# A change to a kernel

A Trainium2 kernel in raw Bass. Each change is traced through the code before it is run; then its result is given, and at the end why.

## The inputs

The reference program's inputs, by name, type and shape:

~~~text
L0_attn_x: float32 [8, 256, 128]
L0_attn_wq: float32 [1024, 128]
L0_attn_w_kv_down: float32 [64, 128]
L0_attn_w_k_up: float32 [1024, 64]
L0_attn_w_v_up: float32 [1024, 64]
L0_attn_wo: float32 [128, 1024]
L0_ffn_gate_w: float32 [128, 8]
L0_ffn_gate_b: float32 [8]
L0_ffn_w1: float32 [8, 128, 512]
L0_ffn_b1: float32 [8, 512]
L0_ffn_w2: float32 [8, 512, 128]
L0_ffn_b2: float32 [8, 128]
~~~

## The kernel

This version passes the check below. Parts that the changes do not touch are left out, as marked.

~~~python
from contextlib import ExitStack
import numpy as np
import concourse.bass as bass
from concourse import mybir
F32 = mybir.dt.float32
F32R = mybir.dt.float32r
BF16 = mybir.dt.bfloat16
I32 = mybir.dt.int32
U32 = mybir.dt.uint32
ALU = mybir.AluOpType
ACT = mybir.ActivationFunctionType
X_AXIS = mybir.AxisListType.X
P = 128
B, S, C = 8, 256, 128
NT = B * S // P
TPB = S // P
H, HD = 16, 64
HALF = HD // 2
LAT = 64
NG = 4
HPG = H // NG
NP = H // 2
NI = 2 * NG
E, FF = 8, 512
FB = FF // P
TOP_K = 2
NR = NT + E - 2
B1W = E * FF // P
BW = B1W + E * C // P
LN_EPS = 1e-5
NEG = -1e30
SW = P + S
def host_constants():
    f = np.float32
    inv = (f(1.0) / f(10000.0) ** (np.arange(0, HD, 2, dtype=f) / f(HD))).astype(f)
    ang = np.arange(S, dtype=f)[None, :] * np.tile(inv, HPG)[:, None]
# ... lines 37 to 49 left out
def wait(eng, s, v):
    if not isinstance(v, int) or v > 0:
        eng.wait_ge(s, v)
def build(nc, x, wqT, w_down, w_downT, w_kupT, w_vup, woT, gate_w, gate_b, w1, b1, w2, b2,
          c_rot, c_ident, c_mask, c_before, c_expert, c_excl, c_incl, c_tile, out):
    with ExitStack() as ctx:
        def sb(name, shape, dt=F32):
            return ctx.enter_context(nc.sbuf_tensor(name, shape, dt))
        def sem(name):
            return ctx.enter_context(nc.semaphore(name))
        bank = [ctx.enter_context(nc.psum_tensor(f"bank{i}", [P, 512], F32)) for i in range(8)]
        s_bank, t_bank, j_bank, o_bank, y_bank = bank[0:2], bank[2:4], bank[4:6], bank[6], bank[7]
        sorted_x = nc.dram_tensor("sorted_x", [NR * P, C], F32).ap()
        sorted_g = nc.dram_tensor("sorted_g", [NR * P, C], F32).ap()
        ident = sb("ident", [P, P])
        mask = sb("mask", [P, SW])
        x_sb = sb("x_sb", [P, NT, C])
        xn = sb("xn", [P, NT, C])
        gate = xn
        xnT_h = sb("xnT_h", [P, NT * P], F32R)
        xnT_l = sb("xnT_l", [P, NT * P], F32R)
        rot = sb("rot", [P, 2, 2 * S])
# ... lines 72 to 76 left out
        lat_all = sb("lat_all", [P, 2, NT, LAT], F32R)
# ... lines 78 to 83 left out
        b2_sb = sb("b2_sb", [3, E * C], BF16)
        rot_out = sb("rot_out", [P, 2, 2, 2 * S])
        staged = sb("staged", [P, 2, 2, 2, S])
        qk_sb = sb("qk_sb", [P, 2, NP, S])
        masked = sb("masked", [P, 2, SW])
        negmax = sb("negmax", [P, 2, 2])
        rowsum = sb("rowsum", [P, 2, 2])
        rden = sb("rden", [P, 2, 2])
        pexp = sb("pexp", [P, 2, SW])
        probs = sb("probs", [P, 2, SW])
        probsT = sb("probsT", [P, 2, 2, SW], F32R)
        lat = sb("lat", [P, 2, 2, 3 * LAT], F32R)
        ctxT = sb("ctxT", [P, NP, S])
        y_keep = sb("y_keep", [P, 4, C])
        gated = sb("gated", [P, 2, C])
        res = sb("res", [P, 2, C])
        def start_tensors():
            with ExitStack() as ph:
                t = {}
                for name, shape, dt in (
                        ("wq_in", [P, H * HD], F32), ("wdn", [LAT, C], F32), ("wdnT", [C, LAT], F32),
                        ("wdnT_h", [C, LAT], F32R), ("wdnT_l", [C, LAT], F32R),
                        ("wkup", [LAT, H * HD], F32), ("wv_sb", [P, NP, LAT], F32), ("wo_sb", [P, NP, C], F32),
                        ("gw", [C, E], F32), ("gw_h", [C, E], F32R), ("gw_l", [C, E], F32R), ("gb", [P, E], F32),
                        ("cex", [P, NT, E], F32), ("cexcl", [P, E, E], F32), ("cincl", [P, E, E], F32),
                        ("ctile", [1, NR, E], F32), ("cbef", [P, P], F32), ("cbef16", [P, P], BF16),
                        ("halfneg", [P, NT], F32), ("zeros", [P, C], F32),
                        ("st6", [P, NT, 6], F32), ("mv", [P, NT, 2], F32), ("veps", [P, NT], F32),
                        ("rstd", [P, NT], F32), ("lg", [P, NT, E], F32), ("top", [P, NT, E], F32),
                        ("topi", [P, NT, E], U32), ("topf", [P, NT, 2], F32), ("estar", [P, NT], F32),
                        ("hot", [P, NT, E], F32), ("hot16", [P, NT, E], BF16), ("cnt_i", [P, E], I32),
                        ("tiles_i", [P, E], I32), ("tiles_f", [P, E], F32), ("prod", [P, 2, E, E], F32),
                        ("excl", [P, E], F32), ("incl", [P, E], F32), ("base", [P, E], F32),
                        ("rank", [P, NT, E], F32), ("rank2", [P, NT, E], F32), ("posf", [P, NT], F32),
                        ("cmp", [1, NR, E], F32), ("tef", [1, NR], F32),
                        ("bias_in", [P, BW], F32), ("bias_rest", [P, 2, BW], F32), ("bias_parts", [P, 3, BW], BF16)):
                    t[name] = ph.enter_context(nc.sbuf_tensor(name, shape, dt))
                return t
        T = start_tensors()
# ... lines 123 to 163 left out
        proj_done = sem("proj_done")
        rope_done = sem("rope_done")
        staged_ready = sem("staged_ready")
# ... lines 167 to 170 left out
        rden_ready = sem("rden_ready")
        probs_ready = sem("probs_ready")
# ... lines 173 to 175 left out
        pv_done = sem("pv_done")
        ctx_ready = sem("ctx_ready")
        lat_ready = sem("lat_ready")
        y_done = sem("y_done")
        y_read = sem("y_read")
        res_ready = sem("res_ready")
        out_done = sem("out_done")
# ... lines 183 to 191 left out
        e_done = sem("e_done")
        z_ready = sem("z_ready")
        g_ready = sem("g_ready")
        g_out = sem("g_out")
        g_in = sem("g_in")
        NC_IN = 7
        rows = (slice(0, P), slice(P, SW))
        def program(eng, start, body, experts):
            start()
            body(0, False)
            experts()
            body(1, False)
            with eng.Fori(2, B - 1) as b:
                body(b, False)
            body(B - 1, True)
        def over_tile_pairs(eng, pair):
            pair(0)
            with eng.Fori(1, NR // 2) as m:
                pair(2 * m)
        def early(b):
            return isinstance(b, int) and b < 2
        block = ctx.enter_context(nc.Block())
        @block.sync
        def _(sp):
            def place(b, g):
                sp.wait_ge(staged_ready, NI * b + 2 * g + 2)
                sp.sem_inc(store_turn, 1)
                wait(sp, scores_done, H * b + HPG * (g + 1) - H)
                for hh in range(HPG):
                    for half in range(2):
                        to = HD * (hh % 2) + HALF * half
                        sp.dma_start(qk_sb[to:to + HALF, :, 2 * g + hh // 2, :],
                                     staged[HALF * hh:HALF * (hh + 1), g % 2, half]).then_inc(qk_in[g], 16)
            def start():
                sp.sem_inc(out_done, 16)
                xv = x.rearrange("b (n p) c -> p (b n) c", p=P)
                def rows_in(q):
                    n = slice(q * NT // 4, (q + 1) * NT // 4)
                    sp.dma_start(x_sb[:, n, :], xv[:, n, :]).then_inc(x_in[q], 16)
                rows_in(0)
                sp.dma_start(T["wdn"][:], w_down).then_inc(wk_in, 16)
                sp.dma_start(T["wkup"][:], w_kupT).then_inc(wk_in, 16)
                sp.dma_start(T["wq_in"][:], wqT).then_inc(wq_in, 16)
                sp.dma_start(ident[:], c_ident).then_inc(id_in, 16)
                sp.dma_start(rot[:], c_rot).then_inc(m_in, 16)
                for q in range(1, 4):
                    rows_in(q)
# ... lines 239 to 257 left out
                for i in range(3):
                    sp.dma_start(b1_sb[i:i + 1, :].rearrange("a (p f) -> a p f", f=B1W),
                                 T["bias_parts"][:, i, 0:B1W]).then_inc(fb_spread, 16)
                    sp.dma_start(b2_sb[i:i + 1, :].rearrange("a (p f) -> a p f", p=P),
                                 T["bias_parts"][:, i, B1W:BW]).then_inc(fb_spread, 16)
            def store(b):
                ov = out.rearrange("b (n p) c -> b p n c", p=P)[bass.ds(b, 1)].rearrange("a p n c -> (a p) n c")
                sp.dma_start(ov, res[:]).then_inc(out_done, 16)
            def body(b, last):
                if not last:
                    for g in range(NG):
                        place(b + 1, g)
                if not early(b):
                    sp.wait_ge(res_ready, b - 1)
                    sp.sem_inc(store_turn, 1)
                    store(b)
                if last:
                    for k in range(2):
                        sp.wait_ge(res_ready, B - 1 + k)
                        store(k)
            def experts():
                sp.wait_ge(scattered, 16 * NT)
                def pair(j):
                    for i in range(2):
                        wait(sp, xsT_done, j + i - 1)
                        sp.dma_start(xs[:, i, :], sorted_x[bass.ds((j + i) * P, P), :]).then_inc(xs_in[i], 16)
                over_tile_pairs(sp, pair)
                for q in range(2):
                    n = slice(q * NR // 2, (q + 1) * NR // 2)
                    sp.wait_ge(g_ready, q + 1)
                    sp.dma_start(sorted_g.rearrange("(j p) c -> p j c", p=P)[:, n, :], z[:, n, :]).then_inc(g_out, 16)
            program(sp, start, body, experts)
            sp.wait_ge(out_done, 16 * B + 16)
        @block.gpsimd
        def _(pool):
            def rotated(b, n):
                pool.wait_ge(rope_done, NI * b + n + 1)
                g = n // 2
                if g >= 2:
                    pool.wait_ge(qk_in[g - 2], 128 * b + 128)
                else:
                    wait(pool, qk_in[g + 2], 128 * b)
                pool.tensor_tensor(staged[:, g % 2, :, n % 2, :], rot_out[:, n % 2, :, 0:S], rot_out[:, n % 2, :, S:2 * S],
                                   op=ALU.add).then_inc(staged_ready, 1)
            def scale(b, h):
                pool.wait_ge(rden_ready, H * b + h + 1)
                wait(pool, probsT_done, H * b + h - 1)
                pool.sem_inc(scale_turn, 1)
                for i, c in enumerate(rows):
                    m = pool.tensor_scalar(probs[:, h % 2, c], pexp[:, h % 2, c], rden[:, h % 2, i:i + 1], 1.0,
                                           ALU.mult, ALU.mult)
                m.then_inc(probs_ready, 1)
            def scatter(n):
                if n == 0:
                    pool.wait_ge(zero_out, 16)
                    pool.wait_ge(pos_ready, 1)
                pool.indirect_dma_start(
                    out=sorted_x, out_offset=bass.IndirectOffsetOnAxis(ap=pos[:, n:n + 1], axis=0),
                    in_=xn[:, n, :], in_offset=None).then_inc(scattered, 16)
            def gather(n):
                if n == 0:
                    pool.wait_ge(scattered, 16 * NT)
                    pool.wait_ge(g_out, 32)
                pool.indirect_dma_start(
                    out=gate[:, n, :], out_offset=None, in_=sorted_g,
                    in_offset=bass.IndirectOffsetOnAxis(ap=pos[:, n:n + 1], axis=0)).then_inc(g_in, 16)
            def start():
                pool.memset(T["zeros"][:], 0.0).then_inc(zero_ready, 1)
                pool.memset(mask[:, P:2 * P], 0.0)
                pool.memset(lat[:].bitcast(F32), 0.0)
                pool.memset(T["halfneg"][:], -0.5).then_inc(zero_ready, 1)
                pool.wait_ge(zero_ready, 2)
                for q in range(4):
                    n = slice(q * NT // 4, (q + 1) * NT // 4)
                    pool.wait_ge(var_ready, q + 1)
                    pool.tensor_tensor(T["rstd"][:, n], T["veps"][:, n], T["halfneg"][:, n],
                                       op=ALU.pow).then_inc(rstd_ready, 1)
                    if q < 2:
                        for n in (2 * q, 2 * q + 1):
                            rotated(0, n)
                for n in range(4, NI):
                    rotated(0, n)
            def body(b, last):
                for h in range(H):
                    if not early(b):
                        if h + 1 < H:
                            scale(b, h + 1)
                        elif not last:
                            scale(b + 1, 0)
                    elif h == H - 1 and b == 1:
                        scale(2, 0)
                    if h % 2 == 0 and h > 0 and not last:
                        rotated(b + 1, h // 2 - 1)
                    if early(b) and h >= 4:
                        for n in ((2 * h - 8, 2 * h - 7) if h < 8 else (h,)):
                            (scatter, gather)[b](n)
                if not last:
                    rotated(b + 1, NI - 1)
            program(pool, start, body, lambda: None)
        @block.vector
        def _(dve):
            step = [0]
            def then(ins):
                step[0] += 1
                ins.then_inc(dve_step, 1)
                dve.wait_ge(dve_step, step[0])
            def rotate(b, n):
                dve.wait_ge(proj_done, NI * b + n + 1)
                wait(dve, staged_ready, NI * b + n - 1)
                for r in range(2):
                    m = dve.tensor_tensor(rot_out[:, n % 2, r, :], j_bank[n % 2][:], rot[:, r, :], op=ALU.mult)
                m.then_inc(rope_done, 1)
            def row_max(b, h):
                for i, c in enumerate(rows):
                    t = dve.tensor_tensor_reduce(masked[:, h % 2, c], s_bank[h % 2][:, c], mask[:, c], -1.0, -NEG * 1e8,
                                                 ALU.add, ALU.min, negmax[:, h % 2, i:i + 1])
                t.then_inc(masked_ready, 1)
            def denominators(b, h, ahead=True):
                dve.wait_ge(exp_done, H * b + h + 1)
                if ahead:
                    dve.wait_ge(scores_done, H * b + h + 3)
                dve.reciprocal(rden[:, h % 2, :], rowsum[:, h % 2, :]).then_inc(rden_ready, 1)
            def scale(b, h):
                dve.wait_ge(rden_ready, H * b + h + 1)
                wait(dve, probsT_done, H * b + h - 1)
                for i, c in enumerate(rows):
                    m = dve.tensor_scalar(probs[:, h % 2, c], pexp[:, h % 2, c], rden[:, h % 2, i:i + 1], None, ALU.mult)
                m.then_inc(probs_ready, 1)
            def probs_low(b, h):
                dve.wait_ge(probsT_high, H * b + h + 1)
                dve.tensor_tensor(probsT[:, h % 2, 1, :], t_bank[h % 2][:, 0:SW], probsT[:, h % 2, 0, :].bitcast(F32),
                                  op=ALU.subtract).then_inc(probsT_ready, 1)
            def stats(q):
                dve.wait_ge(x_in[q], 16)
                n4 = range(q * NT // 4, (q + 1) * NT // 4)
                for n in n4:
                    last = dve.bn_stats(T["st6"][:, n, :], x_sb[:, n, :])
                then(last)
                for n in n4:
                    last = dve.bn_aggr(T["mv"][:, n, :], T["st6"][:, n, :])
                then(last)
                n = slice(q * NT // 4, (q + 1) * NT // 4)
                dve.tensor_scalar(T["veps"][:, n], T["mv"][:, n, 1], LN_EPS, None, ALU.add).then_inc(var_ready, 1)
            def normalise(q):
                dve.wait_ge(rstd_ready, q + 1)
                for n in range(q * NT // 4, (q + 1) * NT // 4):
                    dve.tensor_scalar(xn[:, n, :], x_sb[:, n, :], T["mv"][:, n, 0:1], T["rstd"][:, n:n + 1],
                                      ALU.subtract, ALU.mult).then_inc(xn_ready, 1)
            def turned_low(q):
                dve.wait_ge(xT_high, q + 1)
                c = slice(q * 512, (q + 1) * 512)
                dve.tensor_tensor(xnT_l[:, c], bank[q][:], xnT_h[:, c].bitcast(F32), op=ALU.subtract).then_inc(xT_low, 1)
# ... lines 410 to 427 left out
            def route_place():
# ... lines 429 to 446 left out
                then(dve.tensor_reduce(T["tef"][:], T["cmp"][:], X_AXIS, ALU.add))
                dve.tensor_scalar(tile_e[:], T["tef"][:], float(E - 1), None, ALU.min).then_inc(tile_ready, 1)
            def split_biases():
                parts, rest = T["bias_parts"], T["bias_rest"]
# ... lines 451 to 456 left out
            def start():
                def weight_low(n, lo, hi, whole, k):
                    dve.wait_ge(wsplit_high, n + 1)
                    dve.scalar_tensor_tensor(out=lo, in0=whole, scalar=k, in1=hi.bitcast(F32), op0=ALU.mult,
                                             op1=ALU.subtract).then_inc(wsplit_low, 1)
                dve.memset(ones16[:], 1.0).then_inc(hot_ready, 1)
                stats(0)
                normalise(0)
                weight_low(0, wq_l[:], wq_h[:], T["wq_in"][:], HD ** -0.5)
                for q in range(2):
                    dve.wait_ge(wk_high, q + 1)
                    c = slice(q * 512, (q + 1) * 512)
                    dve.tensor_tensor(wk_l[:, c], bank[4 + q][:], wk_h[:, c].bitcast(F32),
                                      op=ALU.subtract).then_inc(wk_low, 1)
                turned_low(0)
                dve.wait_ge(m_in, 48)
                for n in range(2):
                    rotate(0, n)
                for q in range(1, 4):
                    stats(q)
                    normalise(q)
                    for n in (2 * q, 2 * q + 1):
                        rotate(0, n)
                    turned_low(q)
                weight_low(1, T["wdnT_l"][:], T["wdnT_h"][:], T["wdnT"][:], 1.0)
                weight_low(2, T["gw_l"][:], T["gw_h"][:], T["gw"][:], 1.0)
                for q in range(2):
                    dve.wait_ge(lat_high, q + 1)
                    n = slice(q * NT // 2, (q + 1) * NT // 2)
                    dve.tensor_tensor(lat_all[:, 1, n, :], bank[2 + q][:].rearrange("p (n l) -> p n l", l=LAT),
                                      lat_all[:, 0, n, :].bitcast(F32), op=ALU.subtract).then_inc(lat_low, 1)
                dve.wait_ge(zero_ready, 2)
                for h in range(3):
                    dve.wait_ge(scores_done, h + 1)
                    if h == 2:
                        dve.wait_ge(exp_done, 1)
                    row_max(0, h)
                dve.wait_ge(c_in, 16 * NC_IN)
                dve.tensor_copy(T["cbef16"][:], T["cbef"][:]).then_inc(hot_ready, 1)
                denominators(0, 0, ahead=False)
                scale(0, 0)
            def body(b, last):
                for h in range(H):
                    if h + 1 < H:
                        denominators(b, h + 1, ahead=(h + 3 < H or not last))
                    elif not last:
                        denominators(b + 1, 0)
                    if h + 3 < H:
                        row_max(b, h + 3)
                    elif not last:
                        row_max(b + 1, h + 3 - H)
                    if early(b) and (h + 1 < H or b == 0):
                        scale(b + (h + 1) // H, (h + 1) % H)
                    if h == 0:
                        wait(dve, pv_done, H * b)
                        dve.tensor_copy(lat[:, :, :, LAT:2 * LAT],
                                        lat_all[:, :, bass.ds(2 * b, 2), :].bitcast(F32)).then_inc(lat_ready, 1)
                    probs_low(b, h)
                    if h % 2 == 0 and h > 0 and not last:
                        rotate(b + 1, h // 2 - 1)
                    if isinstance(b, int) and b == 0 and h < 4:
                        (route_top, route_index, split_biases, route_place)[h]()
                if not last:
                    rotate(b + 1, NI - 1)
                dve.wait_ge(y_done, b + 1)
                if early(b):
                    dve.tensor_copy(y_keep[:, 2 * b:2 * b + 2, :].rearrange("p n c -> p (n c)"),
                                    y_bank[:, 0:2 * C]).then_inc(y_read, 1)
                else:
                    dve.wait_ge(g_in, 16 * NT)
                    dve.wait_ge(out_done, 16 * b - 16)
                    dve.tensor_tensor(gated[:].rearrange("p n c -> p (n c)"), y_bank[:, 0:2 * C],
                                      gate[:, bass.ds(2 * b, 2), :].rearrange("p n c -> p (n c)"),
                                      op=ALU.mult).then_inc(y_read, 1)
                    dve.wait_ge(y_read, b + 1)
                    dve.tensor_tensor(res[:], gated[:], x_sb[:, bass.ds(2 * b, 2), :], op=ALU.add).then_inc(res_ready, 1)
                if last:
                    for k in range(2):
                        dve.tensor_tensor(y_keep[:, 2 * k:2 * k + 2, :], y_keep[:, 2 * k:2 * k + 2, :],
                                          gate[:, 2 * k:2 * k + 2, :], op=ALU.mult).then_inc(y_read, 1)
                        dve.wait_ge(y_read, B + k + 1)
                        dve.wait_ge(out_done, 16 * (B - 1 + k))
                        dve.tensor_tensor(res[:], y_keep[:, 2 * k:2 * k + 2, :], x_sb[:, 2 * k:2 * k + 2, :],
                                          op=ALU.add).then_inc(res_ready, 1)
            def experts():
                def pair(j):
                    dve.wait_ge(xsT_done, j + 2)
                    wait(dve, h_done, j)
                    dve.tensor_copy(xsT[:].rearrange("p i n -> p (i n)"), bank[0][:, 0:2 * P]).then_inc(xsT_ready, 2)
                    for i in range(2):
                        dve.wait_ge(hidT_done, j + i + 1)
                        wait(dve, e_done, j + i - 1)
                        dve.tensor_copy(hidT[:, i].rearrange("p k n -> p (k n)"), t_bank[i][:]).then_inc(hidT_ready, 1)
                    for i in range(2):
                        dve.wait_ge(e_done, j + i + 1)
                        dve.tensor_scalar(z[:, bass.ds(j + i, 1), :].rearrange("p a c -> p (a c)"), bank[6 + i][:, 0:C],
                                          float(TOP_K), None, ALU.mult).then_inc(z_ready, 1)
                over_tile_pairs(dve, pair)
            program(dve, start, body, experts)
        @block.scalar
        def _(act):
            def exponentials(b, h):
                act.wait_ge(masked_ready, H * b + h + 1)
                wait(act, probs_ready, H * b + h - 1)
                for i, c in enumerate(rows):
                    e = act.activation(pexp[:, h % 2, c], masked[:, h % 2, c], ACT.Exp, bias=negmax[:, h % 2, i:i + 1],
                                       scale=-1.0, accum_out=rowsum[:, h % 2, i:i + 1])
                e.then_inc(exp_done, 1)
            def probs_high(b, h):
                act.wait_ge(probsT_done, H * b + h + 1)
                wait(act, pv_done, H * b + h - 1)
                act.copy(probsT[:, h % 2, 0, :], t_bank[h % 2][:, 0:SW]).then_inc(probsT_high, 1)
            def ctx_out(b, p):
                act.wait_ge(pv_done, H * b + 2 * p + 2)
                if p == 0:
                    wait(act, y_done, b)
                act.copy(ctxT[:, p, :], o_bank[:, 0:S]).then_inc(ctx_ready, 1)
            def start():
                act.wait_ge(wq_in, 16)
                act.mul(wq_h[:], T["wq_in"][:], HD ** -0.5).then_inc(wsplit_high, 1)
                act.wait_ge(wk_done, 1)
                for q in range(2):
                    act.copy(wk_h[:, q * 512:(q + 1) * 512], bank[4 + q][:]).then_inc(wk_high, 1)
                for q in range(4):
                    act.wait_ge(xT_done, q + 1)
                    act.copy(xnT_h[:, q * 512:(q + 1) * 512], bank[q][:]).then_inc(xT_high, 1)
                act.wait_ge(w_in, 48)
                act.copy(T["wdnT_h"][:], T["wdnT"][:]).then_inc(wsplit_high, 1)
                act.wait_ge(c_in, 16 * NC_IN)
                act.copy(T["gw_h"][:], T["gw"][:]).then_inc(wsplit_high, 1)
                act.wait_ge(vo_done, 1)
                for q in range(2):
                    act.copy(vo_sb[:, 4 * q:4 * q + 4, :].rearrange("p n c -> p (n c)"), bank[6 + q][:]).then_inc(vo_ready, 1)
                for q in range(2):
                    act.wait_ge(lat_done, q + 1)
                    n = slice(q * NT // 2, (q + 1) * NT // 2)
                    act.copy(lat_all[:, 0, n, :], bank[2 + q][:].rearrange("p (n l) -> p n l", l=LAT)).then_inc(lat_high, 1)
                for h in range(2):
                    exponentials(0, h)
            def body(b, last):
                for h in range(H):
                    if h + 2 < H:
                        exponentials(b, h + 2)
                    elif not last:
                        exponentials(b + 1, h + 2 - H)
                    probs_high(b, h)
                    if h % 2 == 0 and h > 0:
                        ctx_out(b, h // 2 - 1)
                ctx_out(b, NP - 1)
            def experts():
                def pair(j):
                    for i in range(2):
                        act.wait_ge(h_done, j + i + 1)
                        wait(act, hidT_done, j + i - 1)
                        act.activation(hid[:, i, :], j_bank[i][:], ACT.Gelu).then_inc(hid_ready, 1)
                over_tile_pairs(act, pair)
                for q in range(2):
                    n = slice(q * NR // 2, (q + 1) * NR // 2)
                    act.wait_ge(z_ready, (q + 1) * NR // 2)
                    act.activation(z[:, n, :], z[:, n, :], ACT.Silu).then_inc(g_ready, 1)
            program(act, start, body, experts)
        @block.tensor
        def _(pe):
            def split_matmul(o, lhs, rhs, start=True, stop=True):
                (lh, ll), (rh, rl) = lhs, rhs
                pe.matmul(o, lh, rh, start=start, stop=False)
                pe.matmul(o, lh, rl, start=False, stop=False)
                return pe.matmul(o, ll, rh, start=False, stop=stop)
            def project(b, n):
                g, w = n // 2, ((wq_h, wq_l), (wk_h, wk_l))[n % 2]
                wait(pe, rope_done, NI * b + n - 1)
                for half in range(2):
                    c = slice((2 * g + half) * P, (2 * g + half + 1) * P)
                    m = split_matmul(j_bank[n % 2][:, half * S:(half + 1) * S], [v[:, c] for v in w],
                                     [v[:, bass.ds(b * S, S)] for v in (xnT_h, xnT_l)])
                m.then_inc(proj_done, 1)
            def scores(b, h):
                r, p = slice(HD * (h % 2), HD * (h % 2) + HD), h // 2
                if h % HPG == 0:
                    pe.wait_ge(qk_in[h // HPG], 128 * b + 128)
                wait(pe, masked_ready, H * b + h - 1)
                pe.matmul(s_bank[h % 2][:, 0:P], qk_sb[r, 0, p, 0:P], qk_sb[r, 1, p, 0:P], start=True, stop=True)
                pe.matmul(s_bank[h % 2][:, P:SW], qk_sb[r, 0, p, P:S], qk_sb[r, 1, p, :],
                          start=True, stop=True).then_inc(scores_done, 1)
            def turn(b, h):
                pe.wait_ge(probs_ready, H * b + h + 1)
                wait(pe, probsT_ready, H * b + h - 1)
                for k in range(3):
                    t = pe.transpose(t_bank[h % 2][:, k * P:(k + 1) * P], probs[:, h % 2, k * P:(k + 1) * P], ident[:])
                t.then_inc(probsT_done, 1)
            def values(b, h):
                if h == 0:
                    pe.wait_ge(lat_ready, b + 1)
                if h % 2 == 0:
                    wait(pe, ctx_ready, NP * b + h // 2)
                pe.wait_ge(probsT_ready, H * b + h + 1)
                c = slice(LAT, 3 * LAT) if h % 2 == 0 else slice(0, 2 * LAT)
                split_matmul(o_bank[:, 0:S], [lat[:, k, 0, c] for k in range(2)],
                             [probsT[:, h % 2, k, 0:S] for k in range(2)], start=(h % 2 == 0), stop=False)
                split_matmul(o_bank[:, P:S], [lat[:, k, 1, c] for k in range(2)],
                             [probsT[:, h % 2, k, S:SW] for k in range(2)], start=False,
                             stop=(h % 2 == 1)).then_inc(pv_done, 1)
            def output(b, p):
                if p == 0:
                    wait(pe, y_read, b)
                pe.wait_ge(ctx_ready, NP * b + p + 1)
                for i in range(2):
                    m = pe.matmul(y_bank[:, i * C:(i + 1) * C], ctxT[:, p, i * P:(i + 1) * P], vo_sb[:, p, :],
                                  start=(p == 0 and i == 0), stop=(p == NP - 1), skip_group_check=True)
                if p == NP - 1:
                    m.then_inc(y_done, 1)
# ... lines 668 to 672 left out
            def count_tokens():
                hot16 = T["hot16"]
                pe.wait_ge(hot_ready, 3)
                pe.matmul(y_bank[:, 0:NT * E], T["cbef16"][:], hot16[:].rearrange("p n e -> p (n e)"),
                          start=True, stop=False, skip_group_check=True)
                for n in range(NT - 1):
                    pe.matmul(y_bank[:, (n + 1) * E:NT * E].rearrange("p (n e) -> p n e", e=E), ones16[:],
                              hot16[:, n:n + 1, :].broadcast_to([P, NT - 1 - n, E]),
                              start=False, stop=(n == NT - 2), skip_group_check=True)
                for n in range(NT):
                    m = pe.matmul(y_bank[:, 256:256 + E], ones16[:], hot16[:, n, :], start=False, stop=(n == NT - 1),
                                  skip_group_check=True)
                m.then_inc(cnt_done, 1)
# ... lines 686 to 721 left out
            def body(b, last):
                for h in range(H):
                    if h + 3 < H:
                        scores(b, h + 3)
                    elif not last:
                        scores(b + 1, h + 3 - H)
                    if isinstance(b, int) and b == 0 and h == 0:
                        pe.wait_ge(lat_low, 2)
                    turn(b, h)
                    if h > 0:
                        values(b, h - 1)
                    first = isinstance(b, int) and b == 0
                    if first and h == 2:
                        count_tokens()
                    if first and h == 7:
                        pe.wait_ge(pos_ready, 1)
                        for p in range(3):
                            output(b, p)
                    elif h % 2 and h >= (9 if first else 3):
                        output(b, h // 2 - 1)
                    if h % 2 and not last and h < H - 1:
                        project(b + 1, h // 2)
                values(b, H - 1)
                if not last:
                    project(b + 1, NI - 1)
                output(b, NP - 1)
            def experts():
                pe.wait_ge(fb_spread, 96)
                pe.wait_ge(f_in, 16 * (1 + FB))
                pe.wait_ge(tile_ready, 1)
                pe.wait_ge(masked_ready, H + 3)
                pe.wait_ge(rope_done, 2 * NI)
                pe.wait_ge(y_read, 1)
                def pair(j):
                    e = [pe.value_load(tile_e[0:1, bass.ds(j + i, 1)], min_val=0, max_val=E - 1) for i in range(2)]
                    for i in range(2):
                        wait(pe, xs_in[i], j * 8 + 16)
                        wait(pe, xsT_ready, j)
                        pe.transpose(bank[0][:, i * P:(i + 1) * P], xs[:, i, :], ident[:]).then_inc(xsT_done, 1)
                    for i in range(2):
                        pe.wait_ge(xsT_ready, j + 2)
                        wait(pe, hid_ready, j + i - 1)
                        pe.matmul(j_bank[i][:], ones16[0:3, :], b1_sb[:, bass.ds(e[i] * FF, FF)], start=True, stop=False)
                        pe.matmul(j_bank[i][:], xsT[:, i, :], w1_sb[:, bass.ds(e[i] * FF, FF)],
                                  start=False, stop=True).then_inc(h_done, 1)
                    for i in range(2):
                        pe.wait_ge(hid_ready, j + i + 1)
                        wait(pe, hidT_ready, j + i - 1)
                        for k in range(FB):
                            t = pe.transpose(t_bank[i][:, k * P:(k + 1) * P], hid[:, i, k * P:(k + 1) * P], ident[:])
                        t.then_inc(hidT_done, 1)
                    for i in range(2):
                        pe.wait_ge(hidT_ready, j + i + 1)
                        wait(pe, z_ready, j + i - 1)
                        pe.matmul(bank[6 + i][:, 0:C], ones16[0:3, :], b2_sb[:, bass.ds(e[i] * C, C)], start=True, stop=False)
                        for k in range(FB):
                            m = pe.matmul(bank[6 + i][:, 0:C], hidT[:, i, k, :],
                                          w2_sb[:, k, :, :].rearrange("p e c -> p (e c)")[:, bass.ds(e[i] * C, C)],
                                          start=False, stop=(k == FB - 1))
                        m.then_inc(e_done, 1)
                over_tile_pairs(pe, pair)
                pe.wait_ge(z_ready, NR)
            program(pe, start, body, experts)
def kernel(**inputs):
    import concourse.bacc as bacc
    from concourse.bass_utils import run_bass_kernel_spmd
    g = {k: np.asarray(v) for k, v in inputs.items()}
    by_half = lambda w: w.reshape(NG, HPG, 2, HALF, -1).transpose(4, 0, 2, 1, 3).reshape(w.shape[1], H * HD)
    arrays = {
        "x": g["L0_attn_x"],
        "wqT": by_half(g["L0_attn_wq"]),
        "w_down": g["L0_attn_w_kv_down"],
        "w_downT": g["L0_attn_w_kv_down"].T,
        "w_kupT": by_half(g["L0_attn_w_k_up"]),
        "w_vup": g["L0_attn_w_v_up"].reshape(NP, 2 * HD, LAT).transpose(1, 0, 2),
        "woT": g["L0_attn_wo"].reshape(C, NP, 2 * HD).transpose(2, 1, 0),
        "gate_w": g["L0_ffn_gate_w"],
        "gate_b": g["L0_ffn_gate_b"],
        "w1": g["L0_ffn_w1"],
        "b1": g["L0_ffn_b1"],
        "w2": g["L0_ffn_w2"],
        "b2": g["L0_ffn_b2"],
        **host_constants(),
    }
    arrays = {k: np.ascontiguousarray(v) for k, v in arrays.items()}
    nc = bacc.Bacc("TRN2", target_bir_lowering=False, num_devices=1)
    aps = {k: nc.dram_tensor(f"in_{k}", v.shape, mybir.dt.from_np(v.dtype), kind="ExternalInput").ap()
           for k, v in arrays.items()}
    out = nc.dram_tensor("out", (B, S, C), F32, kind="ExternalOutput").ap()
    build(nc, **aps, out=out)
    r = run_bass_kernel_spmd(nc, [{f"in_{k}": v for k, v in arrays.items()}], core_ids=[0])
    return r.results[0]["out"]
~~~

## The check

Each version is built for the chip and then run in the instruction-level simulator with its race detector on. The run must end, and the outputs must be finite and agree with the reference within bounds. A version can fail by a data race, a semaphore race, a deadlock, NaN or inf, wrong values, a read of memory that it has not written, or a refusal by the build. The simulator fills memory that was never written with NaN and refuses most reads of bytes that still belong to an earlier tile.

## Change 1, to the kernel above

~~~diff
--- before.py
+++ after.py
@@ -87,14 +87,14 @@
         qk_sb = sb("qk_sb", [P, 2, NP, S])
         masked = sb("masked", [P, 2, SW])
         negmax = sb("negmax", [P, 2, 2])
-        rowsum = sb("rowsum", [P, 2, 2])
-        rden = sb("rden", [P, 2, 2])
-        pexp = sb("pexp", [P, 2, SW])
+        rowsum = sb("rowsum", [P, 4, 2])
+        rden = sb("rden", [P, 4, 2])
+        pexp = sb("pexp", [P, 4, SW])
         probs = sb("probs", [P, 2, SW])
         probsT = sb("probsT", [P, 2, 2, SW], F32R)
         lat = sb("lat", [P, 2, 2, 3 * LAT], F32R)
         ctxT = sb("ctxT", [P, NP, S])
-        y_keep = sb("y_keep", [P, 4, C])
+        y_keep = sb("y_keep", [P, 2, C])
         gated = sb("gated", [P, 2, C])
         res = sb("res", [P, 2, C])
         def start_tensors():
@@ -195,21 +195,28 @@
         g_out = sem("g_out")
         g_in = sem("g_in")
         NC_IN = 7
+        POOL_HEADS = 5
         rows = (slice(0, P), slice(P, SW))
-        def program(eng, start, body, experts):
+        def program(eng, start, body, finish, experts):
             start()
             body(0, False)
+            finish(0)
             experts()
             body(1, False)
             with eng.Fori(2, B - 1) as b:
                 body(b, False)
             body(B - 1, True)
+            finish(B - 1)
         def over_tile_pairs(eng, pair):
             pair(0)
             with eng.Fori(1, NR // 2) as m:
                 pair(2 * m)
-        def early(b):
-            return isinstance(b, int) and b < 2
+        def at(b, *which):
+            return isinstance(b, int) and b in which
+        def after(b, h):
+            return (b, h + 1) if h + 1 < H else (b + 1, 0)
+        def by_pool(b, h):
+            return not at(b, 0, 1) or (b == 0 and h < POOL_HEADS)
         block = ctx.enter_context(nc.Block())
         @block.sync
         def _(sp):
@@ -264,17 +271,22 @@
                 ov = out.rearrange("b (n p) c -> b p n c", p=P)[bass.ds(b, 1)].rearrange("a p n c -> (a p) n c")
                 sp.dma_start(ov, res[:]).then_inc(out_done, 16)
             def body(b, last):
-                if not last:
-                    for g in range(NG):
-                        place(b + 1, g)
-                if not early(b):
+                if not at(b, 0):
+                    place(b, NG - 1)
+                if not at(b, 0, 1):
                     sp.wait_ge(res_ready, b - 1)
                     sp.sem_inc(store_turn, 1)
+                    store(b - 1)
+                if not last:
+                    for g in range(NG - 1):
+                        place(b + 1, g)
+                else:
+                    sp.wait_ge(res_ready, B - 1)
+                    store(0)
+            def finish(b):
+                if b == B - 1:
+                    sp.wait_ge(res_ready, B)
                     store(b)
-                if last:
-                    for k in range(2):
-                        sp.wait_ge(res_ready, B - 1 + k)
-                        store(k)
             def experts():
                 sp.wait_ge(scattered, 16 * NT)
                 def pair(j):
@@ -286,7 +298,7 @@
                     n = slice(q * NR // 2, (q + 1) * NR // 2)
                     sp.wait_ge(g_ready, q + 1)
                     sp.dma_start(sorted_g.rearrange("(j p) c -> p j c", p=P)[:, n, :], z[:, n, :]).then_inc(g_out, 16)
-            program(sp, start, body, experts)
+            program(sp, start, body, finish, experts)
             sp.wait_ge(out_done, 16 * B + 16)
         @block.gpsimd
         def _(pool):
@@ -304,7 +316,7 @@
                 wait(pool, probsT_done, H * b + h - 1)
                 pool.sem_inc(scale_turn, 1)
                 for i, c in enumerate(rows):
-                    m = pool.tensor_scalar(probs[:, h % 2, c], pexp[:, h % 2, c], rden[:, h % 2, i:i + 1], 1.0,
+                    m = pool.tensor_scalar(probs[:, h % 2, c], pexp[:, h % 4, c], rden[:, h % 4, i:i + 1], 1.0,
                                            ALU.mult, ALU.mult)
                 m.then_inc(probs_ready, 1)
             def scatter(n):
@@ -337,23 +349,19 @@
                             rotated(0, n)
                 for n in range(4, NI):
                     rotated(0, n)
+                scale(0, 0)
             def body(b, last):
                 for h in range(H):
-                    if not early(b):
-                        if h + 1 < H:
-                            scale(b, h + 1)
-                        elif not last:
-                            scale(b + 1, 0)
-                    elif h == H - 1 and b == 1:
-                        scale(2, 0)
-                    if h % 2 == 0 and h > 0 and not last:
-                        rotated(b + 1, h // 2 - 1)
-                    if early(b) and h >= 4:
+                    if not (last and h == H - 1) and by_pool(*after(b, h)):
+                        scale(*after(b, h))
+                    if h == 1 and not at(b, 0):
+                        rotated(b, NI - 1)
+                    if h % 2 and h > 1 and not last:
+                        rotated(b + 1, (h - 3) // 2)
+                    if at(b, 0, 1) and h >= 4:
                         for n in ((2 * h - 8, 2 * h - 7) if h < 8 else (h,)):
                             (scatter, gather)[b](n)
-                if not last:
-                    rotated(b + 1, NI - 1)
-            program(pool, start, body, lambda: None)
+            program(pool, start, body, lambda b: None, lambda: None)
         @block.vector
         def _(dve):
             step = [0]
@@ -361,12 +369,13 @@
                 step[0] += 1
                 ins.then_inc(dve_step, 1)
                 dve.wait_ge(dve_step, step[0])
-            def rotate(b, n):
-                dve.wait_ge(proj_done, NI * b + n + 1)
-                wait(dve, staged_ready, NI * b + n - 1)
-                for r in range(2):
-                    m = dve.tensor_tensor(rot_out[:, n % 2, r, :], j_bank[n % 2][:], rot[:, r, :], op=ALU.mult)
-                m.then_inc(rope_done, 1)
+            def rotate(b, n, r):
+                if r == 0:
+                    dve.wait_ge(proj_done, NI * b + n + 1)
+                    wait(dve, staged_ready, NI * b + n - 1)
+                m = dve.tensor_tensor(rot_out[:, n % 2, r, :], j_bank[n % 2][:], rot[:, r, :], op=ALU.mult)
+                if r == 1:
+                    m.then_inc(rope_done, 1)
             def row_max(b, h):
                 for i, c in enumerate(rows):
                     t = dve.tensor_tensor_reduce(masked[:, h % 2, c], s_bank[h % 2][:, c], mask[:, c], -1.0, -NEG * 1e8,
@@ -376,12 +385,12 @@
                 dve.wait_ge(exp_done, H * b + h + 1)
                 if ahead:
                     dve.wait_ge(scores_done, H * b + h + 3)
-                dve.reciprocal(rden[:, h % 2, :], rowsum[:, h % 2, :]).then_inc(rden_ready, 1)
+                dve.reciprocal(rden[:, h % 4, :], rowsum[:, h % 4, :]).then_inc(rden_ready, 1)
             def scale(b, h):
                 dve.wait_ge(rden_ready, H * b + h + 1)
                 wait(dve, probsT_done, H * b + h - 1)
                 for i, c in enumerate(rows):
-                    m = dve.tensor_scalar(probs[:, h % 2, c], pexp[:, h % 2, c], rden[:, h % 2, i:i + 1], None, ALU.mult)
+                    m = dve.tensor_scalar(probs[:, h % 2, c], pexp[:, h % 4, c], rden[:, h % 4, i:i + 1], None, ALU.mult)
                 m.then_inc(probs_ready, 1)
             def probs_low(b, h):
                 dve.wait_ge(probsT_high, H * b + h + 1)
@@ -471,12 +480,14 @@
                 turned_low(0)
                 dve.wait_ge(m_in, 48)
                 for n in range(2):
-                    rotate(0, n)
+                    for r in range(2):
+                        rotate(0, n, r)
                 for q in range(1, 4):
                     stats(q)
                     normalise(q)
                     for n in (2 * q, 2 * q + 1):
-                        rotate(0, n)
+                        for r in range(2):
+                            rotate(0, n, r)
                     turned_low(q)
                 weight_low(1, T["wdnT_l"][:], T["wdnT_h"][:], T["wdnT"][:], 1.0)
                 weight_low(2, T["gw_l"][:], T["gw_h"][:], T["gw"][:], 1.0)
@@ -494,50 +505,58 @@
                 dve.wait_ge(c_in, 16 * NC_IN)
                 dve.tensor_copy(T["cbef16"][:], T["cbef"][:]).then_inc(hot_ready, 1)
                 denominators(0, 0, ahead=False)
-                scale(0, 0)
+            def latents(b):
+                wait(dve, pv_done, H * b)
+                dve.tensor_copy(lat[:, :, :, LAT:2 * LAT],
+                                lat_all[:, :, bass.ds(2 * b, 2), :].bitcast(F32)).then_inc(lat_ready, 1)
+            def gate_product(b):
+                dve.wait_ge(y_done, b + 1)
+                dve.wait_ge(g_in, 16 * NT)
+                dve.wait_ge(out_done, 16 * b)
+                dve.tensor_tensor(gated[:].rearrange("p n c -> p (n c)"), y_bank[:, 0:2 * C],
+                                  gate[:, bass.ds(2 * b, 2), :].rearrange("p n c -> p (n c)"),
+                                  op=ALU.mult).then_inc(y_read, 1)
+            def residual(b):
+                dve.wait_ge(y_read, b + 1)
+                dve.tensor_tensor(res[:], gated[:], x_sb[:, bass.ds(2 * b, 2), :], op=ALU.add).then_inc(res_ready, 1)
             def body(b, last):
                 for h in range(H):
-                    if h + 1 < H:
-                        denominators(b, h + 1, ahead=(h + 3 < H or not last))
-                    elif not last:
-                        denominators(b + 1, 0)
+                    if not (last and h == H - 1):
+                        denominators(*after(b, h), ahead=(h + 3 < H or (h + 1 < H and not last)))
                     if h + 3 < H:
                         row_max(b, h + 3)
                     elif not last:
                         row_max(b + 1, h + 3 - H)
-                    if early(b) and (h + 1 < H or b == 0):
-                        scale(b + (h + 1) // H, (h + 1) % H)
+                    if not last and not by_pool(*after(b, h)):
+                        scale(*after(b, h))
+                    probs_low(b, h)
                     if h == 0:
-                        wait(dve, pv_done, H * b)
-                        dve.tensor_copy(lat[:, :, :, LAT:2 * LAT],
-                                        lat_all[:, :, bass.ds(2 * b, 2), :].bitcast(F32)).then_inc(lat_ready, 1)
-                    probs_low(b, h)
-                    if h % 2 == 0 and h > 0 and not last:
-                        rotate(b + 1, h // 2 - 1)
-                    if isinstance(b, int) and b == 0 and h < 4:
+                        latents(b)
+                        if not at(b, 0, 1):
+                            rotate(b, NI - 1, 1)
+                    elif not last:
+                        if h % 2:
+                            rotate(b + 1, h // 2, 0)
+                        else:
+                            rotate(b + 1, h // 2 - 1, 1)
+                    if h == 2 and not at(b, 0, 1):
+                        gate_product(b - 1)
+                    if h == 3 and not at(b, 0, 1):
+                        residual(b - 1)
+                    if at(b, 0) and h < 4:
                         (route_top, route_index, split_biases, route_place)[h]()
-                if not last:
-                    rotate(b + 1, NI - 1)
-                dve.wait_ge(y_done, b + 1)
-                if early(b):
-                    dve.tensor_copy(y_keep[:, 2 * b:2 * b + 2, :].rearrange("p n c -> p (n c)"),
-                                    y_bank[:, 0:2 * C]).then_inc(y_read, 1)
+                    if last and h == 8:
+                        dve.wait_ge(out_done, 16 * (B - 1))
+                        then(dve.tensor_tensor(y_keep[:], y_keep[:], gate[:, 0:2, :], op=ALU.mult))
+                        dve.tensor_tensor(res[:], y_keep[:], x_sb[:, 0:2, :], op=ALU.add).then_inc(res_ready, 1)
+            def finish(b):
+                if b == 0:
+                    rotate(1, NI - 1, 1)
+                    dve.wait_ge(y_done, 1)
+                    dve.tensor_copy(y_keep[:].rearrange("p n c -> p (n c)"), y_bank[:, 0:2 * C]).then_inc(y_read, 1)
                 else:
-                    dve.wait_ge(g_in, 16 * NT)
-                    dve.wait_ge(out_done, 16 * b - 16)
-                    dve.tensor_tensor(gated[:].rearrange("p n c -> p (n c)"), y_bank[:, 0:2 * C],
-                                      gate[:, bass.ds(2 * b, 2), :].rearrange("p n c -> p (n c)"),
-                                      op=ALU.mult).then_inc(y_read, 1)
-                    dve.wait_ge(y_read, b + 1)
-                    dve.tensor_tensor(res[:], gated[:], x_sb[:, bass.ds(2 * b, 2), :], op=ALU.add).then_inc(res_ready, 1)
-                if last:
-                    for k in range(2):
-                        dve.tensor_tensor(y_keep[:, 2 * k:2 * k + 2, :], y_keep[:, 2 * k:2 * k + 2, :],
-                                          gate[:, 2 * k:2 * k + 2, :], op=ALU.mult).then_inc(y_read, 1)
-                        dve.wait_ge(y_read, B + k + 1)
-                        dve.wait_ge(out_done, 16 * (B - 1 + k))
-                        dve.tensor_tensor(res[:], y_keep[:, 2 * k:2 * k + 2, :], x_sb[:, 2 * k:2 * k + 2, :],
-                                          op=ALU.add).then_inc(res_ready, 1)
+                    gate_product(b)
+                    residual(b)
             def experts():
                 def pair(j):
                     dve.wait_ge(xsT_done, j + 2)
@@ -552,15 +571,15 @@
                         dve.tensor_scalar(z[:, bass.ds(j + i, 1), :].rearrange("p a c -> p (a c)"), bank[6 + i][:, 0:C],
                                           float(TOP_K), None, ALU.mult).then_inc(z_ready, 1)
                 over_tile_pairs(dve, pair)
-            program(dve, start, body, experts)
+            program(dve, start, body, finish, experts)
         @block.scalar
         def _(act):
             def exponentials(b, h):
                 act.wait_ge(masked_ready, H * b + h + 1)
-                wait(act, probs_ready, H * b + h - 1)
+                wait(act, probs_ready, H * b + h - 3)
                 for i, c in enumerate(rows):
-                    e = act.activation(pexp[:, h % 2, c], masked[:, h % 2, c], ACT.Exp, bias=negmax[:, h % 2, i:i + 1],
-                                       scale=-1.0, accum_out=rowsum[:, h % 2, i:i + 1])
+                    e = act.activation(pexp[:, h % 4, c], masked[:, h % 2, c], ACT.Exp, bias=negmax[:, h % 2, i:i + 1],
+                                       scale=-1.0, accum_out=rowsum[:, h % 4, i:i + 1])
                 e.then_inc(exp_done, 1)
             def probs_high(b, h):
                 act.wait_ge(probsT_done, H * b + h + 1)
@@ -600,8 +619,11 @@
                     elif not last:
                         exponentials(b + 1, h + 2 - H)
                     probs_high(b, h)
+                    if h == 0 and not at(b, 0, 1):
+                        ctx_out(b - 1, NP - 1)
                     if h % 2 == 0 and h > 0:
                         ctx_out(b, h // 2 - 1)
+            def finish(b):
                 ctx_out(b, NP - 1)
             def experts():
                 def pair(j):
@@ -614,7 +636,7 @@
                     n = slice(q * NR // 2, (q + 1) * NR // 2)
                     act.wait_ge(z_ready, (q + 1) * NR // 2)
                     act.activation(z[:, n, :], z[:, n, :], ACT.Silu).then_inc(g_ready, 1)
-            program(act, start, body, experts)
+            program(act, start, body, finish, experts)
         @block.tensor
         def _(pe):
             def split_matmul(o, lhs, rhs, start=True, stop=True):
@@ -725,25 +747,27 @@
                         scores(b, h + 3)
                     elif not last:
                         scores(b + 1, h + 3 - H)
-                    if isinstance(b, int) and b == 0 and h == 0:
+                    if at(b, 0) and h == 0:
                         pe.wait_ge(lat_low, 2)
                     turn(b, h)
                     if h > 0:
                         values(b, h - 1)
-                    first = isinstance(b, int) and b == 0
-                    if first and h == 2:
+                    elif not at(b, 0, 1):
+                        values(b - 1, H - 1)
+                    if at(b, 0) and h == 2:
                         count_tokens()
-                    if first and h == 7:
+                    if at(b, 0) and h == 7:
                         pe.wait_ge(pos_ready, 1)
                         for p in range(3):
                             output(b, p)
-                    elif h % 2 and h >= (9 if first else 3):
+                    elif h == 1 and not at(b, 0, 1):
+                        output(b - 1, NP - 1)
+                    elif h % 2 and h >= (9 if at(b, 0) else 3):
                         output(b, h // 2 - 1)
-                    if h % 2 and not last and h < H - 1:
+                    if h % 2 == 0 and not last:
                         project(b + 1, h // 2)
+            def finish(b):
                 values(b, H - 1)
-                if not last:
-                    project(b + 1, NI - 1)
                 output(b, NP - 1)
             def experts():
                 pe.wait_ge(fb_spread, 96)
@@ -781,7 +805,7 @@
                         m.then_inc(e_done, 1)
                 over_tile_pairs(pe, pair)
                 pe.wait_ge(z_ready, NR)
-            program(pe, start, body, experts)
+            program(pe, start, body, finish, experts)
 def kernel(**inputs):
     import concourse.bacc as bacc
     from concourse.bass_utils import run_bass_kernel_spmd
~~~

### Trace

1. Hunks in order.
   - Buffers: `rowsum`, `rden` and `pexp` go from 2 to 4 slots; `y_keep` goes from 4 to 2 rows.
   - Helpers: `POOL_HEADS = 5`, `finish`, `at`, `after` and `by_pool` are added. `finish(0)` runs before `experts`, and `finish(B - 1)` runs at the end.
   - SP: `place` of group 3 moves to the next body; stores run in the order 1..6, 0, 7; semaphores `res_ready`, `out_done`.
   - Pool: `scale` covers heads 0..4 of batch 0 and everything from batch 2; `rotated(b, 7)` moves to h = 1 of the next body.
   - Vector: `rotate` is split by `r`; `ahead=` is rewritten; `latents` follows `probs_low`; `gate_product` and `residual` are deferred one batch; the batch-0 result is written at h == 8 of the last body.
   - Scalar: `exponentials` waits for `probs_ready` at h - 3; `ctx_out(b-1, 7)` is deferred.
   - Tensor: `values(b-1, 15)` and `output(b-1, 7)` are deferred; `project` moves to even h.

2. Four-slot buffers. `exponentials(b,h)` writes `pexp[:, h % 4]` after `probs_ready` reaches 16b+h-3, so head h-4 has been scaled. H = 16 is a multiple of 4, so head 0 of the next batch follows slot 3. `denominators` writes `rden[:, h % 4]` only after `exp_done` for h, which itself followed the scale of h-4. This closes on `wait(act, probs_ready, H * b + h - 3)`. Per partition, `pexp` adds 3072 bytes, the two small buffers 32, and `y_keep` gives back 1024. The total cannot be formed from the printed lines.

3. Rotation. In body(0), h=1 runs rotate(1,0,0), h=2 runs (1,0,1), h=14 runs (1,6,1), h=15 runs (1,7,0), and `finish(0)` runs (1,7,1). In body(1), h=15 runs (2,7,0), and h=0 of body 2 runs (2,7,1). `project(b+1,0)` waits for `rope_done` 8(b+1)-1, which rotate(b,6) meets; `project(b+1,1)` waits for 8(b+1), met at h=0. The experts' wait `rope_done` 2*NI = 16 is met by `finish(0)`. No missing increment is found.

4. Does the staged chain lock? Pool's `rotated(b,7)` at h=1 waits for `rope_done` 8b+8, incremented by Vector at h=0. SP's `place(b,3)` waits for `staged_ready` 8b+8. `scores(b,12)`, the first reader of group 3, is issued at h=9. Pool's `rotated(b+1,2)` at h=7 waits for `qk_in[2]` at 128(b+1), which place(b,2) in the preceding body provides. SP reaches place(b+1,0) after store(b-1), which needs the residual from Vector h=3; that residual does not wait for place(b+1,0). No cycle.

5. Deferred values and output. In body 2, PE h=0 runs turn(2,0) and then values(1,15), giving `pv_done` 32. Vector's `latents(2)` waits for 32 after probs_low(2,0), which needs only turn(2,0). ACT's ctx_out(1,7) then gives `ctx_ready` 16, and values(2,0) at h=1 needs 16. output(1,7) gives `y_done` 2; gate_product(1) at Vector h=2 gives `y_read` 2; output(2,0) at PE h=3 waits for 2. `lat_ready` and `ctx_ready` agree, and no lock is found.

6. Look-ahead for `row_max`. The function has no wait of its own on `scores_done`; it relies on `if ahead: dve.wait_ge(scores_done, H * b + h + 3)` in the preceding `denominators`. The new argument is `ahead=(h + 3 < H or (h + 1 < H and not last))`. By hand for body(0):
   - h=12: denominators(0,13) waits for 16; row_max(0,15) needs 16.
   - h=13: 16 < 16 is false, 14 < 16 holds; it waits for 17; row_max(1,0) needs 17.
   - h=14: 15 < 16 holds; it waits for 18; row_max(1,1) needs 18.
   - h=15: 18 < 16 is false, 16 < 16 is false, so `ahead` is False. denominators(1,0) waits only for `exp_done` 17. The next call is row_max(1,2), which needs `scores_done` 19.

   The old code called `denominators(b + 1, 0)` with the default `ahead=True`, which waited for exactly 19.

7. Does another wait imply 19? The last Vector waits before row_max(1,2) are probs_low(0,14), on `probsT_high` 15, and `exp_done` 17. The first leads back to turn(0,14). PE issued scores(1,1) before that turn, while scores(1,2) belongs to PE h=15. `exp_done` 17 leads back to `masked_ready` 17 and head (1,0) only. rotate(1,6,1) at h=14 waits for `proj_done` 15, project(1,6), issued at PE h=12. probs_low(0,15) would cover the gap, but it comes after `row_max` in the body. So Vector's read of `s_bank[0]` and PE's write by scores(1,2) have no order. Both touch PSUM bank 0 on every quadrant. The Trainium skill's PSUM page says that two engines on one bank and quadrant at once raise a collision, and that the hardware does not arbitrate. The same omission repeats at h=15 of every body except the last.

8. Handover of `probs_ready`. Pool's scale(0,4) makes increment 5 and Vector's scale(0,5) makes increment 6. Vector waits for `rden_ready` 6 and `probsT_done` 4. The latter proves turn(0,3), so only four scales. `scores_done` 8 is issued by PE before turn(0,4), and exponentials(0,5) needs only `probs_ready` 2. Nothing printed orders Pool's fifth increment before Vector's, so turn(0,4)'s wait for 5 could be met by the wrong one. In the schedule, Vector runs `route_place` between `rden_ready` 5 and scale(0,5), which leaves Pool a long lead; its lines are partly left out. This is a second, semaphore suspicion that stays open. The return at (2,0) is ordered by `rden_ready` 33, which Vector issues after scale(1,15).

9. Output buffer. `out_done` begins at 16; stores 1..6 bring it to 112. At h == 8 of body 7 Vector waits for 112 and writes `res`; SP then issues store(0), which will bring it to 128. `finish(7)` calls gate_product(7), whose `dve.wait_ge(out_done, 16 * b)` is again 112, already met. residual(7) then overwrites `res` with only a `y_read` wait of 8. No wait covers store(0)'s read of `res`, so this is a second unordered pair, although several heads of work lie between. SP's final total is 16 + 8*16 = 144, which matches.

10. Remaining places. `y_keep` now holds batch 0 alone, written in `finish(0)`. The product at h == 8 uses `then`, so the residual add waits for it. `gated` is reused only after the previous residual on the same engine; gate_product(k) waits for `out_done` 16k, covering stores up to k-1 for k = 2..6. The experts' bank reuse still waits for `masked_ready` 19, `rope_done` 16 and `y_read` 1.

11. Weighing. The missing `scores_done` 19 at h=15 is absent on every schedule and recurs each batch. The overwrite of `res` during store(0) is a second fault of the same kind. The unordered Pool and Vector increments at head 4 come earlier in program order and are the main alternative, but Pool has a long lead there. The forecast is a data race, first on PSUM bank 0 between scores(1,2) and row_max(1,2).

Verdict before the run: it fails with a data race (chance of passing: 4 in 100).

### Result

The version failed with a semaphore race.

~~~text
SemaphoreRace: DVE (I-1077) increments semaphore 150:probs_ready from 5 to 6 and is not ordered after PE (I-2795)'s wait for it >= 5, which can be met by Pool (I-403) (incremented it to 5) and also by this update: on hardware the wait may pass after either.
~~~

## Trying a fix

Step 8 found it: DVE's 5 to 6 is scale(0,5), Pool's 5 is scale(0,4), and PE's wait for 5 is turn(0,4). Vector must wait for all earlier `probs_ready` increments before its own. The gaps of steps 7 and 9 are closed too.

~~~diff
--- before.py
+++ after.py
@@ -390,4 +390,5 @@
                 dve.wait_ge(rden_ready, H * b + h + 1)
                 wait(dve, probsT_done, H * b + h - 1)
+                wait(dve, probs_ready, H * b + h)
                 for i, c in enumerate(rows):
                     m = dve.tensor_scalar(probs[:, h % 2, c], pexp[:, h % 4, c], rden[:, h % 4, i:i + 1], None, ALU.mult)
@@ -523,5 +524,5 @@
                 for h in range(H):
                     if not (last and h == H - 1):
-                        denominators(*after(b, h), ahead=(h + 3 < H or (h + 1 < H and not last)))
+                        denominators(*after(b, h), ahead=(h + 3 < H or not last))
                     if h + 3 < H:
                         row_max(b, h + 3)
@@ -556,4 +557,5 @@
                     dve.tensor_copy(y_keep[:].rearrange("p n c -> p (n c)"), y_bank[:, 0:2 * C]).then_inc(y_read, 1)
                 else:
+                    dve.wait_ge(out_done, 16 * B)
                     gate_product(b)
                     residual(b)
~~~

Vector's sixth increment now follows Pool's fifth, which needs nothing from scale(0,5), so no cycle forms. The wait for `scores_done` 19 is met by PE before turn(0,15). The wait for `out_done` 128 covers 16 initially, stores 1..6 and store(0), and SP issues store(0) without the final residual. No buffer grows. The remaining risk is a hidden fault in the deferred work or in lines left out. Chance of passing: 86 in 100.

The patched version passed the check.

The run confirms that the patched version passes; it was not run on a chip. The patch cures the semaphore race and keeps the split of heads at `POOL_HEADS`. Its wait is needed at head 5 of batch 0 alone: elsewhere Vector's `scale` waits for a count that its own previous increment or the previous batch supplies. No run tested the hunks for `ahead` and `out_done` alone, so no run shows whether the check needs either; they rest on the reading of the code.

## Why change 1 failed

The rule comes from the message: an increment that a wait did not count, but that could meet it in place of a counted one, must be ordered after that wait, or after the increments that the wait counted. Vector's sixth was ordered after neither. Before the change Vector scaled every head of the first two batches, and Pool began at `scale(2, 0)`, ordered through `rden_ready` 33.

A chip could be harmed. If Pool were late, the transpose could read `probs` slot 0 before Pool had written it. The code settles that possibility; how often it would occur was not run.

The trace in hindsight. Step 8 found the pair and its arithmetic, but left it open because of "a long lead". Step 11 then ranked it below the bank race. A lead gives no order, and the missing edge is as certain on every schedule as the missing `scores_done` 19. Head 5 of batch 0 comes well before head 15, so by the trace's own two findings the semaphore race is met first.

The gaps of steps 6, 7 and 9 hold by the code: `row_max(1, 2)` lacks `scores_done` 19, and `residual(7)` lacks a wait on `store(0)`. The failing run reported neither. The patched version has neither fault.

Step 2 missed a consequence of the same fault. It took `probs_ready` at 16b+h-3 as proof that head h-4 had been scaled. At `exponentials(0, 8)` that count is 5, and Vector's increments could meet it before Pool's `scale(0, 4)` had read slot 0 of `pexp`. The patch restores the proof.

Step 4 has a slip. `rotated(b+1, 2)` has g = 1, so `wait(pool, qk_in[g + 2], 128 * b)` names `qk_in[3]`, not `qk_in[2]`. From b = 1 on, `place(b, 3)` supplies it at the top of the same SP body, needing `staged_ready` 8b+8 from Pool's h = 1; for b = 0 it has to come from SP's `start`, whose lines are partly left out. The absence of a cycle stands.

Step 7 has a slip too. `rotate` waits for `proj_done` only under `if r == 0`, so `rotate(1, 6, 1)` at h = 14 has no such wait. The wait for 15 is in `rotate(1, 6, 0)` at h = 13. It still covers only `project(1, 6)`, issued at PE h = 12, so the gap stands.

To carry over. When a change hands one counting semaphore from one engine to another partway through, check that the new engine's first increment is ordered after the old engine's last, or after each wait that counts the old engine's increments. A lead in time is not that order, and among several unordered pairs the one earliest in the program should be ranked first.
